# A change to a kernel

A Trainium2 kernel in raw Bass. Each change is traced through the code before it is run; then its result is given, and at the end why.

## The inputs

From the reference program:

~~~python
kernel_name = 'mk_gnn_resnorm_d4_gnn_r64_f388a5'
~~~

The reference program's inputs, by name, type and shape:

~~~text
x: float32 [50000, 256]
src: int32 [12500]
dst: int32 [12500]
edge_attr_64: float32 [12500, 64]
L0_gnn_W1: float32 [256, 8, 32]
L0_gnn_a_src1: float32 [8, 32]
L0_gnn_a_dst1: float32 [8, 32]
L0_gnn_b1: float32 [256]
L0_gnn_W2: float32 [256, 1, 256]
L0_gnn_a_src2: float32 [1, 256]
L0_gnn_a_dst2: float32 [1, 256]
L0_gnn_b2: float32 [256]
L1_gnn_Wq: float32 [256, 256]
L1_gnn_bq: float32 [256]
L1_gnn_Wk: float32 [256, 256]
L1_gnn_bk: float32 [256]
L1_gnn_Wv: float32 [256, 256]
L1_gnn_bv: float32 [256]
L2_gnn_W1: float32 [320, 256]
L2_gnn_b1: float32 [256]
L2_gnn_W2: float32 [256, 256]
L2_gnn_b2: float32 [256]
L2_gnn_Wg: float32 [320, 256]
L2_gnn_bg: float32 [256]
L2_gnn_gamma: float32 [256]
L2_gnn_beta: float32 [256]
L3_gnn_W_in: float32 [256, 256]
L3_gnn_b_in: float32 [256]
L3_gnn_W_out: float32 [256, 256]
L3_gnn_b_out: float32 [256]
~~~

## The kernel

This version passes the check below. Parts that the changes do not touch are left out, as marked.

~~~python
import itertools
from contextlib import ExitStack, contextmanager
import numpy as np
import concourse.bass as bass
from concourse import mybir
P = 128
F32 = mybir.dt.float32
I32 = mybir.dt.int32
ALU = mybir.AluOpType
ACT = mybir.ActivationFunctionType
AXX = mybir.AxisListType.X
BIG = 1e30
# ... lines 13 to 15 left out
class Stage:
    count = 0
    def __init__(self, nc):
        self.nc, self.sems, self.ctx = nc, [], ExitStack()
        Stage.count += 1
        self.tag = f"s{Stage.count}_"
    def __enter__(self):
        return self
    def sb(self, name, shape, dt=F32, n=None):
        if n is None:
            return self.ctx.enter_context(self.nc.sbuf_tensor(self.tag + name, shape, dt))
        return [self.ctx.enter_context(self.nc.sbuf_tensor(f"{self.tag}{name}{i}", shape, dt)) for i in range(n)]
    def ps(self, name, n):
        return [self.ctx.enter_context(self.nc.psum_tensor(f"{self.tag}{name}{i}", [P, 512], F32)) for i in range(n)]
    def sem(self, name, n=None):
        got = [self.nc.alloc_semaphore(self.tag + (name if n is None else f"{name}{i}")) for i in range(n or 1)]
        self.sems += got
        return got[0] if n is None else got
    def __exit__(self, *e):
        self.ctx.close()
# ... lines 36 to 38 left out
def upto(sems, u, j, back=0, inc=1):
    n = len(sems)
    assert back <= n
    return sems[(u - back) % n], (j + 1 if u >= back else j + 0) * inc
class Chain:
    def __init__(self, eng, sem, per=None, turn=0):
        self.eng, self.sem, self.per = eng, sem, per
        self.base, self.k = (0 if per is None else turn * per), 0
    def __call__(self, ins):
        ins.then_inc(self.sem, 1)
        self.k += 1
    def wait(self):
        self.eng.wait_ge(self.sem, self.base + self.k)
    def close(self):
        assert self.k == self.per, (self.k, self.per)
def heads(ap, h):
    return ap.rearrange("p (h j) -> p h j", h=h)
def col(ap, t):
    return ap[:, bass.ds(t, 1)]
def tile_of(tab, t):
    return tab[bass.ds(t, 1)].rearrange("o p d -> (o p) d")
class Net:
    def __init__(self, nc, a, ctx, edge_ctx):
        self.nc, self.a = nc, a
# ... lines 63 to 68 stand in the diff
        assert T % 4 == 0 and T <= P and C == 2 and self.N < OFF_TABLE
        dram = lambda name, shape, dt=F32: nc.dram_tensor(name, shape, dt).ap()
        self.proj_dst = dram("proj_dst", [T, P, D])
        self.out1 = dram("out1", [2 * R, D])
        self.x1 = dram("x1", [2 * R, D])
        self.x2 = dram("x2", [2 * R, D])
        self.msg = dram("msg", [T, P, D])
        self.x3 = dram("x3", [T, P, D])
        self.h = dram("h", [2 * R, D])
        self.h2 = dram("h2", [2 * R, D])
        self.eq_tab = dram("eq_tab", [T, P, P])
        self.ends = dram("ends", [T, 2, D])
        self.rep = dram("rep", [self.N, 1], I32)
        sb = lambda name, shape, dt=F32: ctx.enter_context(nc.sbuf_tensor(name, shape, dt))
        self.w12 = sb("w12", [P, C, D])
        self.w_in = sb("w_in", [P, C, D])
        self.w_out = sb("w_out", [P, C, D])
# ... lines 86 to 95 left out
        self.table_row = sb("table_row", [P, T], I32)
# ... lines 97 to 113 left out
        self.att2 = sb("att2", [P, 2, D])
# ... lines 115 to 122 left out
        self.first = sb("first", [T, P])
# ... lines 124 to 131 left out
        self.dots2 = sb("dots2", [P, 5, T])
# ... lines 133 to 137 left out
class Segments:
    def __init__(self, net, st, H):
        T = net.T
        self.net, self.T = net, T
        self.fwd = st.sb("seg_fwd", [T, H * P])
        self.bwd = st.sb("seg_bwd", [T, H * P])
        self.diag = st.sb("seg_diag", [T, 2, H, T])
        self.ends = st.sb("seg_ends", [T, 2, H])
        self.cross = st.sb("seg_cross", [T, 2, H])
        self.ask = st.sem("seg_ask")
        self.got = st.sem("seg_got")
        self.bank = st.ps("seg_bank", 4)
        self.asked = 0
        self.given = 0
    def cross_pe(self, pe, n, is_max):
        T, net, nc, bank = self.T, self.net, self.net.nc, self.bank
# ... lines 154 to 164 left out
        mm.then_inc(self.got, 1)
    def _ask(self, ch):
# ... lines 167 to 169 left out
        ch.eng.wait_ge(self.got, self.asked)
    def sum_dve(self, ch, tot, val, n):
        T, net, nc, m = self.T, self.net, self.net.nc, n * P
# ... lines 173 to 187 left out
        for buf, i, mask in ((self.fwd, 0, net.first), (self.bwd, 1, net.last)):
# ... lines 189 to 194 left out
        T, net, nc, m = self.T, self.net, self.net.nc, n * P
# ... lines 196 to 225 left out
def setup(net):
    nc, a, T, D, H, C, N, R = net.nc, net.a, net.T, net.D, net.H, net.C, net.N, net.R
    with Stage(nc) as st:
# ... lines 229 to 264 left out
        bank = st.ps("setup_bank", 4)
        block = st.ctx.enter_context(nc.Block())
# ... lines 267 to 280 left out
        def _(sp):
            with nc.allow_non_contiguous_dma("three biases as columns, once"):
                for dst, src in loads:
                    sp.dma_start(dst, src).then_inc(loaded, 16)
# ... lines 285 to 333 left out
        def _(act):
            act.wait_ge(transposed, 1)
            for m in range(C):
                mv = nc.scalar.activation(w1t[:, m, :], bank[m][:, 0:D], ACT.Copy)
            mv.then_inc(w1t_ready, 1)
            act.wait_ge(transposed, 2)
            for c in range(C):
                mv = nc.scalar.activation(net.w12[:, c, :], bank[2 + c][:, 0:D], ACT.Copy)
            mv.then_inc(w12_ready, 1)
        @block.vector
        def _(dve):
# ... lines 345 to 378 left out
            for k in range(2):
# ... lines 380 to 385 left out
                V.tensor_copy(net.att2[:, k, :], bank[1][:, 0:D]).then_inc(v_used, 1)
            dve.wait_ge(v_used, 2)
            for c in range(C):
                for k in range(2):
                    ch.wait()
                    ch(V.tensor_tensor(prod[:], net.w1s[:, c, 0:D], net.att2[:, 1 - k, :], ALU.mult))
# ... lines 392 to 396 left out
            ch(V.tensor_tensor(prod[:], net.att2[:, 0, :], net.att2[:, 1, :], ALU.add))
# ... lines 398 to 417 left out
            ch(V.tensor_scalar(net.first[:], key[:, 0:P], key[:, 1:2], None, ALU.is_equal))
# ... lines 419 to 421 left out
            for m in (net.first, net.last, net.is_rep):
# ... lines 423 to 428 left out
            for pen, m in ((net.pen_lower, net.lower), (net.pen_upper, net.upper), (net.pen_same, net.same),
                           (net.pen_first, net.first), (net.pen_last, net.last)):
# ... lines 431 to 461 left out
def ln_stats(net, dve, chain, j, S, ready, parts, var, slots=None):
# ... lines 463 to 486 left out
    return net.nc.scalar.activation(out, x, ACT.Identity, bias=s[:, 12 + i:13 + i], scale=s[:, 20 + i:21 + i])
def normed(net, out, x, s, i):
    return net.nc.vector.tensor_scalar(out, x, s[:, 2 * i:2 * i + 1], s[:, 20 + i:21 + i], ALU.subtract, ALU.mult)
def load_store(eng, turns, n, load, store):
    for u in range(n):
        load(0, u)
    with eng.Fori(0, turns - 1) as j:
        for u in range(n):
            store(j, u)
            load(j + 1, u)
# ... lines 497 to 502 left out
def gather(net, out, table, index):
    return net.nc.gpsimd.indirect_dma_start(out, None, table, bass.IndirectOffsetOnAxis(index, 0))
class Unmet:
    G, POWERS, POWERED = 2, 4, 8
    def __init__(self, net, ctx, tag, units):
        nc = net.nc
        self.net, self.nc, self.D, self.C, self.N, self.tag, self.ctx = net, nc, net.D, net.C, net.N, tag, ctx
        self.rows = self.G * P
        self.units = units
        G, C, D = self.G, net.C, net.D
# ... lines 513 to 525 left out
    def sb(self, name, shape, n=None):
        if n is None:
            return self.ctx.enter_context(self.nc.sbuf_tensor(f"{self.tag}_{name}", shape, F32))
        return [self.ctx.enter_context(self.nc.sbuf_tensor(f"{self.tag}_{name}{i}", shape, F32)) for i in range(n)]
    def sem(self, name):
        return self.nc.alloc_semaphore(f"{self.tag}_{name}")
    def at(self, j, u, lag):
        j, u = j + (u - lag) // 2, (u - lag) % 2
        return (j, u) if not isinstance(j, int) or 0 <= 2 * j + u < self.units else None
    @staticmethod
    def past(eng, sem, value):
        if not isinstance(value, int) or value > 0:
            eng.wait_ge(sem, value)
# ... lines 539 to 582 left out
        V.tensor_scalar(s[:, 28:30], s[:, 25:28:2], EPS, None, ALU.add).then_inc(self.var3_ready, 1)
        ch.close()
    def third_norm(self, dve, j, u):
        s = self.S[u]
        dve.wait_ge(self.dev3, j * 2 + (u + 1))
        self.past(dve, self.x3_free, j * 2 + (u - 1))
        for g in range(self.G):
            nm = self.nc.vector.tensor_scalar(self.X3[u][:, g, :], self.Z[u][:, g, :], s[:, 24 + 2 * g:25 + 2 * g], s[:, 32 + g:33 + g],
                                              ALU.subtract, ALU.mult)
        nm.then_inc(self.x3_ready, 1)
    def pow_1(self, gp, j, u):
        hold(self.net, gp, self.scales_in, j * 2 + (u + 1))
        n = self.POWERS
        first = self.POWERED + 4 - n
        self.nc.gpsimd.tensor_tensor(self.S[u][:, first:first + n], self.S[u][:, 8 - n:8], self.net.neg_half[:, 0:n], ALU.pow).then_inc(self.scaled, 1)
    def pow_3(self, gp, j, u):
        s = self.S[u]
# ... lines 600 to 609 stand in the diff
        self.HT = self.sb("ht", [P, C, G * P])
        self.xt_in = [self.sem(f"xt_loaded{u}") for u in range(2)]
        self.stored = [self.sem(f"stored{u}") for u in range(2)]
        self.ht_ready, self.out_made, self.w_made, self.w_ready, self.var5_ready, self.var5_eps, self.dev5, self.o_ready = (
            self.sem(n) for n in ("ht_ready", "out_made", "w_made", "w_ready", "var5_ready", "var5_eps", "dev5", "o_ready"))
        self.x3_free = self.w_made
# ... lines 616 to 624 stand in the diff
        sp.dma_start(self.XT[u][:], self.net.a["x_t"][:, bass.ds(row, self.rows)].rearrange("(c p) n -> p c n", p=P)).then_inc(self.xt_in[u], 16)
    def store(self, sp, j, u):
        sp.wait_ge(self.o_ready, j * 2 + (u + 1))
        if isinstance(j, int) and 2 * j + u == self.units - 1:
            sp.wait_ge(self.stored[1 - u], (j + 1) * 16)
        row = self.first_row(j, u)
        sp.dma_start(self.net.a["out"][bass.ds(row, self.rows), :].rearrange("(g p) d -> p g d", p=P), self.W[u][:]).then_inc(self.stored[u], 16)
    def project(self, pe, j, u):
        pe.wait_ge(self.xt_in[u], (j + 1) * 16)
        self.past(pe, self.u_ready, j * 2 + u)
        for g in range(self.G):
            for c in range(self.C):
                mm = self.nc.tensor.matmul(self.pr[:, g * self.D:(g + 1) * self.D], self.XT[u][:, c, g * P:(g + 1) * P], self.net.w12[:, c, :],
                                           start=c == 0, stop=c == self.C - 1)
        mm.then_inc(self.projected, 1)
    def hidden(self, pe, j, u):
        pe.wait_ge(self.x3t_ready, j * 2 + (u + 1))
# ... lines 642 to 675 left out
    def add_out(self, dve, j, u):
        V = self.nc.vector
        dve.wait_ge(self.out_made, j * 2 + (u + 1))
        self.past(dve, self.stored[u], j * 16)
# ... lines 680 to 689 left out
    PIECES = 4
    def turn_sp(self, sp, j, u, gap):
        if v := self.at(j, u, -2):
            self.load(sp, *v)
        gap()
        gap()
        if v := self.at(j, u, 5):
            self.store(sp, *v)
        gap()
        gap()
    def turn_pe(self, pe, j, u, gap):
        if v := self.at(j, u, 0):
            self.project(pe, *v)
        gap()
        if v := self.at(j, u, 3):
            self.transpose(pe, *v)
        gap()
        if v := self.at(j, u, 4):
            self.out_project(pe, *v)
        gap()
        if v := self.at(j, u, 3):
            self.hidden(pe, *v)
        gap()
    def turn_act(self, act, j, u):
        if v := self.at(j, u, 4):
            self.silu(act, *v)
        if v := self.at(j, u, 3):
            self.move_x3(act, *v)
        if v := self.at(j, u, 1):
            self.scales(act, *v)
        if v := self.at(j, u, 5):
            self.square_w(act, *v)
        if v := self.at(j, u, 0):
            self.square_u(act, *v)
        if v := self.at(j, u, 5):
            self.last_norm(act, *v)
    def turn_dve(self, dve, j, u, gap):
# ... lines 727 to 729 left out
        gap()
# ... lines 731 to 734 left out
        gap()
# ... lines 736 to 739 left out
        gap()
# ... lines 741 to 744 left out
        gap()
    def turn_gp(self, gp, j, u, gap):
        gap()
        gap()
        if v := self.at(j, u, 5):
            self.pow_5(gp, *v)
        if v := self.at(j, u, 2):
            self.pow_3(gp, *v)
        if v := self.at(j, u, 0):
            self.pow_1(gp, *v)
        gap()
        gap()
class Sources(Unmet):
    POWERS, POWERED = 6, 44
    def __init__(self, net, ctx):
        super().__init__(net, ctx, "s", net.T // 2)
        G, D = self.G, net.D
        self.X1 = self.sb("x1_rows", [P, G, D], 2)
        self.X2 = self.sb("x2_rows", [P, G, D], 2)
        self.H = self.sb("h_rows", [P, G, D], 2)
        self.HB = self.sb("h_biased", [P, G, D])
        self.b_in = self.sb("b_in_rows", [P, D])
        self.x1_out, self.x2_out, self.h_out = ([self.sem(f"{n}_stored{u}") for u in range(2)] for n in ("x1", "x2", "h"))
        self.x_rows_ready, self.h_ready, self.h_biased = self.sem("x_rows_ready"), self.sem("h_ready"), self.sem("h_biased_ready")
        self.b_in_loaded = self.sem("b_in_loaded")
    def banks(self, tp, hh):
        self.tp, self.hh = tp, hh
    def rows_of(self, tab, j, u):
        row = self.net.R + (2 * j + u) * self.rows
        return tab[row:row + self.rows, :].rearrange("(g p) d -> p g d", p=P)
# ... lines 775 to 782 left out
        net, D = self.net, self.D
# ... lines 784 to 813 left out
def project1(net):
    nc, a, D, C, T, H, R = net.nc, net.a, net.D, net.C, net.T, net.H, net.R
    NX, NH, AHEAD = 6, 4, 4
    with Stage(nc) as st:
        src = Sources(net, st.ctx)
# ... lines 819 to 825 left out
        got, k_in, hs_out, hd_out, eq_out = (st.sem(f"a_{n}", m) for n, m in (
# ... lines 827 to 829 left out
        hds, hss = (st.ps(f"a_ps_{n}", 2) for n in ("d", "s"))
        tps, prs = st.ps("a_ps", 2)
        src.banks(*st.ps("a_ps_rows", 2))
        TURNS = src.units + 5
        past = src.past
        block = st.ctx.enter_context(nc.Block())
        @block.sync
        def _(sp):
# ... lines 838 to 841 left out
            def store_tile(t):
                if 0 <= t < T:
                    sp.wait_ge(hs_ready, t + 1)
                    sp.dma_start(net.out1[R + t * P:R + (t + 1) * P, :], HS[t % NH][:]).then_inc(hs_out[t % NH], 16)
# ... lines 846 to 852 left out
            for i in range(TURNS):
# ... lines 854 to 865 left out
            for u in range(2):
                for done in (src.x1_out[u], src.x2_out[u], src.h_out[u]):
                    sp.wait_ge(done, 16 * (src.units // 2))
        @block.gpsimd
        def _(gp):
            def get(t):
                if t < T:
                    past(gp, tp_made, t - NX + 1)
                    for i in range(2):
                        gather(net, X[t % NX][:, i, :], a["x"], net.index[:, t, i:i + 1]).then_inc(got[t % NX], 16)
            for t in range(AHEAD):
                get(t)
            for i in range(TURNS):
# ... lines 879 to 886 left out
        def _(pe):
            def transposes(t):
                if t < T:
                    pe.wait_ge(got[t % NX], 32 * (t // NX + 1))
# ... lines 891 to 912 left out
            for i in range(TURNS):
# ... lines 914 to 923 left out
        def _(act):
# ... lines 925 to 936 left out
            for i in range(TURNS):
# ... lines 938 to 953 left out
        def _(dve):
# ... lines 955 to 975 left out
            for i in range(TURNS):
# ... lines 977 to 992 left out
def softmax(net, layer):
    nc, T, H = net.nc, net.T, net.H
# ... lines 995 to 997 left out
    with Stage(nc) as st:
# ... lines 999 to 1004 left out
        bank = st.ps("sm_bank", 4)
# ... lines 1006 to 1009 left out
        block = st.ctx.enter_context(nc.Block())
        @block.tensor
        def _(pe):
            if layer == 2:
                for k in range(5):
                    mm = nc.tensor.transpose(bank[k // 4][0:T, k % 4 * P:(k % 4 + 1) * P], net.dots2[:, k, :], net.ident[:])
# ... lines 1016 to 1107 left out
            def _(gp):
                for t in range(T):
                    nc.gpsimd.indirect_dma_start(net.rep, bass.IndirectOffsetOnAxis(net.index[:, t, 2:3], 0), net.index[:, t, 3:4], None,
                                                 bounds_check=net.N - 1, oob_is_err=False).then_inc(reps_out, 16)
                gp.wait_ge(reps_out, 16 * T)
def following(n, j, u):
    return (j, u + 1) if u + 1 < n else (j + 1, 0)
def turns_ahead(eng, turns, first, turn):
    first(0)
# ... lines 1117 to 1119 left out
def gat1(net):
    nc, D, T, R, H = net.nc, net.D, net.T, net.R, net.H
    G, NB = 2, 4
    N = T // G
    with Stage(nc) as st:
# ... lines 1125 to 1133 left out
        ends_out, stored = (st.sem(f"b_{n}", m) for n, m in (("ends_stored", 3), ("out1_stored", 3)))
        ends_in, scattered, msg_ready, summed, o_ready, reps_in, rows_chain, dots_chain = (st.sem(f"b_{n}") for n in (
            "ends_loaded", "scattered", "messages_ready", "summed", "out1_ready", "reps_loaded", "rows_chain", "dots_chain"))
        sums = st.ps("b_sums", 2)
        past = Unmet.past
        two = lambda bank: bank[:, :].rearrange("p (g d) -> p g d", g=G)
        tiles = lambda tab, k: tab[k * G * P:(k + 1) * G * P, :].rearrange("(g p) d -> p g d", p=P)
        block = st.ctx.enter_context(nc.Block())
        @block.sync
        def _(sp):
            def load(k):
                if k < N:
                    past(sp, summed, k - NB + 1)
                    sp.dma_start(EQ[k % NB][:], net.eq_tab[k * G:(k + 1) * G, :, :].rearrange("g p e -> p g e")).then_inc(eq_in[k % NB], 16)
                    past(sp, msg_ready, k - NB + 1)
                    sp.dma_start(X[k % NB][:, :, 0, :], tiles(net.out1[R:2 * R, :], k)).then_inc(x_in[k % NB], 16)
                    sp.dma_start(X[k % NB][:, :, 1, :], net.proj_dst[k * G:(k + 1) * G, :, :].rearrange("g p d -> p g d")).then_inc(x_in[k % NB], 16)
            for k in range(N):
                load(k)
        @block.scalar
        def _(act):
            for k in range(N):
                act.wait_ge(o_ready, k + 1)
                act.dma_start(net.ends[k * G:(k + 1) * G, :, :].rearrange("g r d -> r g d"), O[k % 3][0:2, :, :]).then_inc(ends_out[k % 3], 16)
                act.dma_start(tiles(net.out1, k), O[k % 3][:]).then_inc(stored[k % 3], 16)
            for u in range(3):
                act.wait_ge(ends_out[u], 16 * len(range(u, N, 3)))
            act.dma_start(EF[:], net.ends[:, :, :]).then_inc(ends_in, 16)
        @block.gpsimd
        def _(gp):
            for t in range(T):
                gather(net, net.rep_i[:, t:t + 1], net.rep, net.index[:, t, 0:1]).then_inc(reps_in, 16)
            gp.wait_ge(o_ready, N + 1)
            for u in range(3):
                gp.wait_ge(stored[u], 16 * len(range(u, N, 3)))
            for k, index in enumerate((net.bound_row, net.first_row)):
                nc.gpsimd.indirect_dma_start(net.out1, bass.IndirectOffsetOnAxis(index[:, 0:1], 0), O[N % 3][0:T, 0, :], None,
                                             bounds_check=2 * R - 1, oob_is_err=False).then_inc(scattered, 16)
                gp.wait_ge(scattered, 16 * (k + 1))
        @block.tensor
        def _(pe):
            for k in range(N + 1):
                past(pe, o_ready, k - 1)
                if k == N:
                    pe.wait_ge(ends_in, 16)
                    nc.tensor.matmul(sums[k % 2][0:T, 0:D], net.upper[:], EF[:, 0, :], start=True, stop=True).then_inc(summed, 1)
                else:
                    pe.wait_ge(eq_in[k % NB], 16 * (k // NB + 1))
                    pe.wait_ge(msg_ready, k + 1)
                    for g in range(G):
                        mm = nc.tensor.matmul(sums[k % 2][:, g * D:(g + 1) * D], EQ[k % NB][:, g, :], M[k % 2][:, g, 0, :], start=True, stop=True)
                    mm.then_inc(summed, 1)
        @block.vector
        def _(dve):
# ... lines 1188 to 1198 left out
            def join(k):
                if 0 <= k <= N:
                    dve.wait_ge(summed, k + 1)
                    past(dve, stored[k % 3], 16 * (k // 3))
# ... lines 1203 to 1209 left out
            for i, (w, at) in enumerate(((0, 5 * H), (H, 2 * H))):
# ... lines 1211 to 1214 left out
                dots(V.tensor_reduce(net.dots2[:, 1 + 2 * i:3 + 2 * i, :], prod[:].rearrange("p k h t -> p k t h"), AXX, ALU.add))
# ... lines 1216 to 1219 left out
            ch = Chain(dve, rows_chain)
            dve.wait_ge(reps_in, 16 * T)
            ch(V.tensor_copy(net.src_rep[:], net.rep_i[:]))
            ch(V.tensor_scalar(behind[:], net.pos[:], float(R), None, ALU.add))
            ch.wait()
            ch(V.tensor_scalar(is_dst[:], net.src_rep[:], 0.0, None, ALU.is_ge))
            ch.wait()
            ch(V.tensor_tensor(net.src_rep[:], net.src_rep[:], behind[:], ALU.subtract))
            ch.wait()
            ch(V.tensor_tensor(net.src_rep[:], net.src_rep[:], is_dst[:], ALU.mult))
            ch.wait()
            ch(V.tensor_tensor(net.src_rep[:], net.src_rep[:], behind[:], ALU.add))
            ch.wait()
            ch(V.tensor_copy(net.table_row[:], net.src_rep[:]))
            join(N)
def gather_out1(net):
# ... lines 1236 to 1259 stand in the diff
    N = T // G
    with Stage(nc) as st:
        EQ = st.sb("d_equal", [P, G, P], n=NB)
        O = st.sb("d_out1", [P, G, D], n=NB)
        X = st.sb("d_x", [P, G, D], n=NB)
        A = st.sb("d_agg", [P, G, D], n=2)
        XT = st.sb("d_xt", [P, C, G * P], n=2)
        Y = st.sb("d_y", [P, G, D], n=3)
        S = st.sb("d_small", [P, 32], n=2)
        EF = st.sb("d_ends", [T, 2, D])
        eq_in, o_in, x_in = (st.sem(f"d_{n}", NB) for n in ("eq_loaded", "out1_loaded", "x_gathered"))
        ends_out, stored = (st.sem(f"d_{n}", m) for n, m in (("ends_stored", 2), ("x1_stored", 3)))
        (ends_in, scattered, cleared, weighted_ready, summed, agg_ready, b_ready, tp_made, xt_ready, projected, y_ready, chain, var, dev, shift, x1_ready) = (
            st.sem(f"d_{n}") for n in ("ends_loaded", "scattered", "x_cleared", "weighted", "summed", "agg_ready", "x_biased", "transposed", "xt_ready",
                                       "projected", "y_ready", "dve_chain", "var_ready", "dev_ready", "shift_ready", "x1_ready"))
        sums, tps, prs = (st.ps(f"d_ps_{n}", 2) for n in ("sums", "t", "p"))
        TURNS = N + 5
        past = Unmet.past
        tiles = lambda tab, k: tab[k * G * P:(k + 1) * G * P, :].rearrange("(g p) d -> p g d", p=P)
        two = lambda bank: bank[:, :].rearrange("p (g d) -> p g d", g=G)
        def rows(k):
            return (P, G) if k < N else (T, 1)
        block = st.ctx.enter_context(nc.Block())
        @block.sync
        def _(sp):
            def load(k):
                if k < N:
                    past(sp, summed, k - NB + 1)
                    sp.dma_start(EQ[k % NB][:], net.eq_tab[k * G:(k + 1) * G, :, :].rearrange("g p e -> p g e")).then_inc(eq_in[k % NB], 16)
                    past(sp, agg_ready, k - NB + 1)
                    sp.dma_start(O[k % NB][:], tiles(net.out1, k)).then_inc(o_in[k % NB], 16)
# ... lines 1291 to 1294 left out
            def store(k):
                if 0 <= k < N:
                    sp.wait_ge(x1_ready, k + 1)
                    sp.dma_start(tiles(net.x1, k), Y[k % 3][:]).then_inc(stored[k % 3], 16)
            for k in range(2):
                load(k)
            for i in range(TURNS):
                load(i + 2)
# ... lines 1303 to 1309 left out
        def _(gp):
            def get(k):
                if k <= N:
                    past(gp, y_ready, k - NB + 1)
                if k < N:
                    for g in range(G):
                        t = k * G + g
                        gather(net, X[k % NB][:, g, :], a["x"], net.index[:, t, 1:2]).then_inc(x_in[k % NB], 16)
# ... lines 1318 to 1322 left out
            def power(k):
                if 0 <= k <= N:
                    p, w = rows(k)
# ... lines 1326 to 1332 left out
            for i in range(TURNS):
# ... lines 1334 to 1336 left out
            for u in range(3):
                gp.wait_ge(stored[u], 16 * len(range(u, N, 3)))
# ... lines 1339 to 1343 left out
        def _(pe):
            def total(k):
                if k <= N:
# ... lines 1347 to 1350 left out
                    else:
                        pe.wait_ge(weighted_ready, k + 1)
                        for g in range(G):
                            mm = nc.tensor.matmul(sums[k % 2][:, g * D:(g + 1) * D], EQ[k % NB][:, g, :], net.out1_src[:, k * G + g, :], start=True, stop=True)
                        mm.then_inc(summed, 1)
            def transposes(k):
                if 0 <= k <= N:
                    p, w = rows(k)
# ... lines 1359 to 1364 left out
            def project(k):
                if 0 <= k <= N:
                    p, w = rows(k)
# ... lines 1368 to 1373 left out
            for i in range(TURNS):
# ... lines 1375 to 1378 left out
        def _(act):
# ... lines 1380 to 1386 left out
            def norm(k):
                if 0 <= k <= N:
                    p, w = rows(k)
# ... lines 1390 to 1394 left out
            for i in range(TURNS):
# ... lines 1396 to 1398 left out
        def _(dve):
# ... lines 1400 to 1421 left out
            def bias(k):
                if 0 <= k <= N:
                    p, w = rows(k)
# ... lines 1425 to 1427 left out
            def join(k):
                if 0 <= k <= N:
                    p, w = rows(k)
# ... lines 1431 to 1435 left out
                    past(dve, stored[k % 3], 16 * (k // 3))
# ... lines 1437 to 1448 left out
            for i in range(TURNS):
# ... lines 1450 to 1453 left out
def project_qkv(net):
    nc, D, C, T, H = net.nc, net.D, net.C, net.T, net.H
    U, TURNS = 4, T // 4
    with Stage(nc) as st:
# ... lines 1458 to 1466 left out
        idx, got, tp, xt, pr, kv, qk, sc = (st.sem(f"e_{n}", U) for n in (
            "index_ready", "gathered", "transposed", "xt_ready", "projected", "kv_ready", "product_ready", "scored"))
        tps, qvs, kps = (st.ps(f"e_ps_{n}", 2) for n in ("t", "qv", "k"))
        block = st.ctx.enter_context(nc.Block())
        @block.sync
        def _(sp):
            for k, name in enumerate(("bq", "bv", "bk")):
                sp.dma_start(bias[:, k, :], net.a[name].partition_broadcast(P)).then_inc(bias_in, 16)
        @block.gpsimd
        def _(gp):
            with gp.Fori(0, TURNS) as j:
                for u in range(U):
                    hold(net, gp, *upto(tp, u, j, back=U))
                    nc.gpsimd.tensor_copy(I[u][:, 0:1], col(net.table_row, j * U + u)).then_inc(idx[u], 1)
                    nc.gpsimd.tensor_copy(I[u][:, 1:2], col(net.dst_row, j * U + u)).then_inc(idx[u], 1)
                    hold(net, gp, *upto(idx, u, j, inc=2))
                    for i in range(2):
                        gather(net, X[u][:, i, :], net.x1, I[u][:, i:i + 1]).then_inc(got[u], 16)
        @block.tensor
        def _(pe):
            def transposes(j, u):
                b = u % 2
                pe.wait_ge(*upto(got, u, j, inc=32))
# ... lines 1490 to 1508 left out
            turns_ahead(pe, TURNS, lambda j: transposes(j, 0), turn)
        @block.scalar
        def _(act):
# ... lines 1512 to 1526 left out
            turns_ahead(act, TURNS, lambda j: move(j, 0), turn)
        @block.vector
        def _(dve):
            V = nc.vector
            dve.wait_ge(bias_in, 48)
            with dve.Fori(0, TURNS) as j:
# ... lines 1533 to 1546 left out
def attend(net):
    nc, D, T, R, H = net.nc, net.D, net.T, net.R, net.H
    G, NB = 2, 4
    N = T // G
    with Stage(nc) as st:
# ... lines 1552 to 1558 left out
        ends_out, stored = (st.sem(f"f_{n}", m) for n, m in (("ends_stored", 2), ("x2_stored", 4)))
        ends_in, scattered, msg_ready, summed, y_ready, chain, var, dev, shift, x2_ready = (st.sem(f"f_{n}") for n in (
            "ends_loaded", "scattered", "messages_ready", "summed", "y_ready", "dve_chain", "var_ready", "dev_ready", "shift_ready", "x2_ready"))
        sums = st.ps("f_sums", 2)
        TURNS = N + 3
        past = Unmet.past
        tiles = lambda tab, k: tab[k * G * P:(k + 1) * G * P, :].rearrange("(g p) d -> p g d", p=P)
        two = lambda bank: bank[:, :].rearrange("p (g d) -> p g d", g=G)
        def rows(k):
            return (P, G) if k < N else (T, 1)
        block = st.ctx.enter_context(nc.Block())
        @block.sync
        def _(sp):
            def load(k):
                if k < N:
                    past(sp, summed, k - NB + 1)
                    sp.dma_start(EQ[k % NB][:], net.eq_tab[k * G:(k + 1) * G, :, :].rearrange("g p e -> p g e")).then_inc(eq_in[k % NB], 16)
                    past(sp, y_ready, k - NB + 1)
                    sp.dma_start(X[k % NB][:], tiles(net.x1, k)).then_inc(x_in[k % NB], 16)
# ... lines 1578 to 1581 left out
            def store(k):
                if 0 <= k < N:
                    sp.wait_ge(x2_ready, k + 1)
                    sp.dma_start(tiles(net.x2, k), Y[k % 4][:]).then_inc(stored[k % 4], 16)
            for k in range(3):
                load(k)
            for i in range(TURNS):
                load(i + 3)
# ... lines 1590 to 1596 left out
        def _(gp):
            for k in range(N + 1):
                p, w = rows(k)
                s = S[k % 2]
                gp.wait_ge(var, k + 1)
                nc.gpsimd.tensor_tensor(s[0:p, 20:20 + w], s[0:p, 16:16 + w], net.neg_half[0:p, 0:w], ALU.pow).then_inc(dev, 1)
                gp.wait_ge(dev, k + 1)
                nc.gpsimd.tensor_tensor(s[0:p, 22:22 + w], s[0:p, 18:18 + w], s[0:p, 20:20 + w], ALU.mult).then_inc(shift, 1)
            gp.wait_ge(x2_ready, N + 1)
            for u in range(4):
                gp.wait_ge(stored[u], 16 * len(range(u, N, 4)))
            for k, index in enumerate((net.bound_row, net.first_row)):
                nc.gpsimd.indirect_dma_start(net.x2, bass.IndirectOffsetOnAxis(index[:, 0:1], 0), Y[N % 4][0:T, 0, :], None,
                                             bounds_check=R - 1, oob_is_err=False).then_inc(scattered, 16)
                gp.wait_ge(scattered, 16 * (k + 1))
        @block.tensor
        def _(pe):
            for k in range(N + 1):
                past(pe, y_ready, k - 1)
                if k == N:
                    pe.wait_ge(ends_in, 16)
                    nc.tensor.matmul(sums[k % 2][0:T, 0:D], net.upper[:], EF[:, 0, :], start=True, stop=True).then_inc(summed, 1)
                else:
                    pe.wait_ge(eq_in[k % NB], 16 * (k // NB + 1))
                    pe.wait_ge(msg_ready, k + 1)
                    for g in range(G):
                        mm = nc.tensor.matmul(sums[k % 2][:, g * D:(g + 1) * D], EQ[k % NB][:, g, :], M[k % 2][:, g, :], start=True, stop=True)
                    mm.then_inc(summed, 1)
        @block.scalar
        def _(act):
            for k in range(N + 1):
                p, w = rows(k)
                act.wait_ge(shift, k + 1)
                if k < N:
                    act.wait_ge(ends_out[k % 2], 16 * (k // 2 + 1))
                for g in range(w):
                    mv = nc.scalar.activation(Y[k % 4][0:p, g, :], Y[k % 4][0:p, g, :], ACT.Identity, bias=S[k % 2][0:p, 22 + g:23 + g],
                                              scale=S[k % 2][0:p, 20 + g:21 + g])
                mv.then_inc(x2_ready, 1)
        @block.vector
        def _(dve):
# ... lines 1638 to 1646 left out
            def join(k):
                if 0 <= k <= N:
                    p, w = rows(k)
# ... lines 1650 to 1653 left out
                    past(dve, stored[k % 4], 16 * (k // 4))
# ... lines 1655 to 1673 left out
def mlp(net):
    nc, a, D, C, T, R, DE = net.nc, net.a, net.D, net.C, net.T, net.R, net.DE
    G, NB = 2, 3
    N = T // G
    with Stage(nc) as st:
# ... lines 1679 to 1697 left out
        got, attr_in, eq_in, x2_in = (st.sem(f"g_{n}", NB) for n in ("gathered", "attr_loaded", "eq_loaded", "x2_loaded"))
# ... lines 1699 to 1705 left out
        tps, hds, gts, crs, sums, t3s, hhs = st.ps("g_bank", 7)
        TURNS = N + 5
        past = Unmet.past
        def rows(k):
# ... lines 1710 to 1713 left out
        block = st.ctx.enter_context(nc.Block())
        @block.sync
        def _(sp):
            def load(k):
                if k < N:
                    past(sp, gate_made, k - NB + 1)
                    sp.dma_start(A[k % NB][0:DE, :], a["edge_attr_t"][:, k * G * P:(k + 1) * G * P]).then_inc(attr_in[k % NB], 16)
                    past(sp, summed, k - NB + 1)
                    sp.dma_start(EQ[k % NB][:], net.eq_tab[k * G:(k + 1) * G, :, :].rearrange("g p e -> p g e")).then_inc(eq_in[k % NB], 16)
                    past(sp, b_ready, k - NB + 1)
                    past(sp, y_ready, k - NB + 1)
                    sp.dma_start(X2[k % NB][:], tiles(net.x2, k)).then_inc(x2_in[k % NB], 16)
# ... lines 1726 to 1739 left out
            for k in range(2):
                load(k)
            for i in range(TURNS):
                load(i + 2)
# ... lines 1744 to 1754 left out
        def _(gp):
            def get(k):
                if k < N:
                    past(gp, tp_made, k - NB + 1)
                    for g in range(G):
                        gather(net, X[k % NB][:, g, :], net.x2, net.table_row[:, k * G + g:k * G + g + 1]).then_inc(got[k % NB], 16)
# ... lines 1761 to 1765 left out
            def pow_1(k):
                if 0 <= k <= N:
                    p, w = rows(k)
# ... lines 1769 to 1771 left out
            def pow_2(k):
                if 0 <= k <= N:
                    p, w = rows(k)
# ... lines 1775 to 1786 left out
            for i in range(TURNS):
# ... lines 1788 to 1802 left out
        def _(pe):
            def transposes(k):
                if k < N:
                    pe.wait_ge(got[k % NB], 32 * (k // NB + 1))
# ... lines 1807 to 1856 left out
            def transposes_3(k):
                if 0 <= k <= N:
                    p, w = rows(k)
# ... lines 1860 to 1865 left out
            def hidden_rows(k):
                if 0 <= k <= N:
                    p, w = rows(k)
# ... lines 1869 to 1875 left out
            for i in range(TURNS):
# ... lines 1877 to 1884 left out
        def _(act):
            def silu(k):
                if 0 <= k <= N:
                    p, w = rows(k)
# ... lines 1889 to 1897 left out
            def move_x3(k):
                if 0 <= k <= N:
                    p, w = rows(k)
# ... lines 1901 to 1917 left out
            def norm(k):
                if 0 <= k <= N:
                    p, w = rows(k)
# ... lines 1921 to 1928 left out
            for i in range(TURNS):
# ... lines 1930 to 1936 left out
        def _(dve):
            V = nc.vector
            def bias_rows(k):
                if 0 <= k <= N:
                    p, w = rows(k)
# ... lines 1942 to 1944 left out
            def bias_x2(k):
                if 0 <= k <= N:
                    p, w = rows(k)
# ... lines 1948 to 1951 left out
            def third(k):
                if 0 <= k <= N:
                    p, w = rows(k)
# ... lines 1955 to 1973 left out
            def join(k):
                if 0 <= k <= N:
                    p, w = rows(k)
# ... lines 1977 to 2011 left out
            for i in range(TURNS):
                bias_rows(i - 4)
                bias_x2(i - 1)
                third(i - 2)
                join(i - 1)
                message(i)
def places(T, gaps):
    at = {}
    for s in range(STEPS):
        g0, g1 = gaps * s // STEPS, gaps * (s + 1) // STEPS
        for t in range(T):
            at[g0 + t * (g1 - g0 - 9) // T] = (s, t)
        at[g1 - 5] = (s, T)
    assert len(at) == STEPS * (T + 1)
    return at
def diffuse(net):
    nc, D, T, R = net.nc, net.D, net.T, net.R
# ... lines 2029 to 2035 stand in the diff
        M = st.sb("i_messages", [P, D], n=NM)
        EQ = st.sb("i_equal", [P, P], n=NM)
        Y = st.sb("i_y", [P, D], n=NY)
        EF = st.sb("i_ends", [T, 2, D])
        B = st.sb("i_bound", [T, D])
        scale = st.sb("i_scale", [P, STEPS, T])
        acc_in, got, eq_in, stored = st.sem("i_acc_loaded", T // CHUNK), st.sem("i_gathered", NM), st.sem("i_eq_loaded", NM), st.sem("i_stored", NY)
        scale_ready, summed, added, ends_in, scattered, copied = (
            st.sem(f"i_{n}") for n in ("scale_ready", "summed", "added", "ends_loaded", "scattered", "copied"))
        assert T % NM == 0 and T % NY == 0 and T % CHUNK == 0
        TURNS = dn.units + 5
        GAPS = TURNS * dn.PIECES
        at = places(T, GAPS)
        nth = lambda s, t: s * (T + 1) + t + 1
        block = st.ctx.enter_context(nc.Block())
        def summed_before(eng, q):
# ... lines 2052 to 2054 left out
        def _(sp):
# ... lines 2056 to 2059 left out
            def store(s, t):
                q = s * T + t
                sp.wait_ge(added, nth(s, t))
                sp.dma_start(tabs[(s + 1) % 2][t * P:(t + 1) * P, :], Y[q % NY][:]).then_inc(stored[q % NY], 16)
            def load_ends(s):
                for b in range(NY):
                    sp.wait_ge(stored[b], 16 * (T // NY) * (s + 1))
                sp.dma_start(EF[:], tabs[(s + 1) % 2][0:R, :].rearrange("(t p) d -> t p d", p=P)[:, 0:2, :]).then_inc(ends_in, 16)
            n = itertools.count()
            def gap():
                i = next(n)
                if i in at and at[i][1] < T:
                    load_eq(at[i][0] * T + at[i][1] + AHEAD)
                if i - 2 in at and at[i - 2][1] < T:
                    store(*at[i - 2])
                    if at[i - 2][1] == T - 1:
                        load_ends(at[i - 2][0])
            for u in range(2):
                dn.load(sp, 0, u)
            for q in range(AHEAD):
                load_eq(q)
            for i in range(TURNS):
                dn.turn_sp(sp, i // 2, i % 2, gap)
            for u in range(2):
                sp.wait_ge(dn.stored[u], 16 * (dn.units // 2))
        @block.gpsimd
        def _(gp):
            def get(q):
# ... lines 2088 to 2093 left out
                gather(net, M[q % NM][:], tabs[s % 2], net.table_row[:, t:t + 1]).then_inc(got[q % NM], 16)
# ... lines 2095 to 2098 left out
            n, fetched, upto_q = itertools.count(), 0, AHEAD
            def gap():
                nonlocal fetched, upto_q
                i = next(n)
                if i - 1 in at:
                    s, t = at[i - 1]
                    if t == T:
                        put_bound(s)
                    upto_q = min((s + 1) * T if t < T else STEPS * T, s * T + t + AHEAD + 1)
                for k in range(2):
                    if fetched < upto_q:
                        get(fetched)
                        fetched += 1
            for i in range(TURNS):
                dn.turn_gp(gp, i // 2, i % 2, gap)
            gp.wait_ge(scattered, 16 * STEPS)
        @block.tensor
        def _(pe):
            def total(s, t):
# ... lines 2118 to 2120 left out
                if t == T:
                    pe.wait_ge(ends_in, 16 * (s + 1))
                    nc.tensor.matmul(banks[r % 4][0:T, 0:D], net.upper[:], EF[:, 0, :], start=True, stop=True).then_inc(summed, 1)
                else:
                    pe.wait_ge(eq_in[q % NM], 16 * (q // NM + 1))
                    pe.wait_ge(got[q % NM], 16 * (q // NM + 1))
                    nc.tensor.matmul(banks[r % 4][:, 0:D], EQ[q % NM][:], M[q % NM][:], start=True, stop=True).then_inc(summed, 1)
            n = itertools.count()
            def gap():
                i = next(n)
                if i in at:
                    total(*at[i])
            for i in range(TURNS):
                dn.turn_pe(pe, i // 2, i % 2, gap)
        @block.scalar
        def _(act):
            for c in range(T // CHUNK):
                act.dma_start(acc[:, c * CHUNK:(c + 1) * CHUNK, :],
                              net.h[c * CHUNK * P:(c + 1) * CHUNK * P, :].rearrange("(t p) d -> p t d", p=P)).then_inc(acc_in[c], 16)
            for c in range(4):
                rows = slice(R + c * (R // 4), R + (c + 1) * (R // 4))
                act.dma_start(net.h2[rows, :], net.h[rows, :]).then_inc(copied, 16)
            for i in range(TURNS):
                dn.turn_act(act, i // 2, i % 2)
        @block.vector
        def _(dve):
            V = nc.vector
            def add(s, t):
                q, r = s * T + t, nth(s, t) - 1
                dve.wait_ge(summed, r + 1)
                if t == T:
                    if s:
                        dve.wait_ge(scattered, 16 * s)
                    V.tensor_tensor(B[:], banks[r % 4][0:T, 0:D], EF[:, 1, :], ALU.add).then_inc(added, 1)
                else:
                    if s == 0 and t % CHUNK == 0:
                        dve.wait_ge(acc_in[t // CHUNK], 16)
                    if q >= NY:
                        dve.wait_ge(stored[q % NY], 16 * (q // NY))
                    V.scalar_tensor_tensor(Y[q % NY][:], banks[r % 4][:, 0:D], scale[:, s, t:t + 1], acc[:, t, :], ALU.mult, ALU.add).then_inc(added, 1)
            n = itertools.count()
            def gap():
                i = next(n)
                if i - 1 in at:
                    add(*at[i - 1])
# ... lines 2166 to 2168 left out
            for i in range(TURNS):
                dn.turn_dve(dve, i // 2, i % 2, gap)
    return tabs[STEPS % 2]
def output(net, tab):
    nc, a, D, C, T, N = net.nc, net.a, net.D, net.C, net.T, net.N
    G, NB = 2, 4
    U = T // G
    with Stage(nc) as st:
# ... lines 2177 to 2186 left out
        tps, prs = (st.ps(f"j_ps_{n}", 2) for n in ("t", "p"))
        TURNS = U + 4
        past = Unmet.past
        two = lambda bank: bank[:, :].rearrange("p (g d) -> p g d", g=G)
        tiles = lambda rows, k: rows[k * G * P:(k + 1) * G * P, :].rearrange("(g p) d -> p g d", p=P)
        block = st.ctx.enter_context(nc.Block())
        @block.sync
        def _(sp):
            def load(k):
                if k < U:
                    past(sp, tp_made, k - NB + 1)
                    sp.dma_start(A[k % NB][:], tiles(tab, k)).then_inc(a_in[k % NB], 16)
                    past(sp, y_ready, k - NB + 1)
                    sp.dma_start(X[k % NB][:], tiles(net.x3.rearrange("t p d -> (t p) d"), k)).then_inc(x_in[k % NB], 16)
            for k in range(U):
                load(k)
        @block.gpsimd
        def _(gp):
# ... lines 2205 to 2214 left out
            for i in range(TURNS):
# ... lines 2216 to 2220 left out
        def _(pe):
# ... lines 2222 to 2237 left out
            for i in range(TURNS):
# ... lines 2239 to 2241 left out
        def _(act):
# ... lines 2243 to 2260 left out
            for i in range(TURNS):
# ... lines 2262 to 2265 left out
        def _(dve):
# ... lines 2267 to 2282 left out
            for i in range(TURNS):
# ... lines 2284 to 2286 left out
def build(nc, a):
    with ExitStack() as ctx:
        with ExitStack() as edge_ctx:
            net = Net(nc, a, ctx, edge_ctx)
            setup(net)
            with nc.sbuf_tensor("scores_1", [P, 7 * net.H, net.T], F32) as net.scores:
# ... lines 2293 to 2295 left out
            with nc.sbuf_tensor("scores_2", [P, 2, net.T], F32) as net.scores, nc.sbuf_tensor("out1_src", [P, net.T, net.D], F32) as net.out1_src:
# ... lines 2297 to 2299 left out
            with nc.sbuf_tensor("scores_3", [P, net.H, net.T], F32) as net.scores, nc.sbuf_tensor("v_edge", [P, net.T, net.D], F32) as net.v_edge:
# ... lines 2301 to 2307 left out
    N, E = x.shape[0], src.shape[0]
    T = -(-E // (P - 1))
# ... lines 2310 to 2313 left out
    before = np.concatenate([np.full((1, 1), -1, dst.dtype), key[:-1, -1:]])
# ... lines 2315 to 2353 left out
~~~

## The check

Each version is built for the chip and then run in the instruction-level simulator with its race detector on. The run must end, and the outputs must be finite and agree with the reference within bounds. A version can fail by a data race, a semaphore race, a deadlock, NaN or inf, wrong values, a read of memory that it has not written, or a refusal by the build. The simulator fills memory that was never written with NaN and refuses most reads of bytes that still belong to an earlier tile. The race detector takes semaphore waits and drains, with what follows from them, as order. Queue order serves between TensorE's matmuls and transposes, except in the row-tile case below; on another engine it does not order a compute instruction's write after an earlier compute instruction's read, whatever the distance. It also counts as data races, when nothing orders them, two engines on one PSUM bank and 32-partition quadrant, reads included; two matmuls from different row tiles of one tiling mode into one bank and quadrant; and two Pool instructions in which different Q7 cores both read or both write the same 16 partitions, the cores being counted from each operand's start partition. A wait on an engine's compute instruction covers its earlier compute instructions. Most reads of SBUF or PSUM bytes last written under another tensor's name are refused, padding included.

## Change 1, to the kernel above

~~~diff
--- before.py
+++ after.py
@@ -63,6 +63,7 @@
         self.N, self.D = a["x"].shape
         self.T = T = a["key_rows"].shape[0]
         self.R = R = T * P
+        self.early = 36
         self.H, self.DE = 8, a["edge_attr_t"].shape[0]
         D, H = self.D, self.H
         self.C = C = D // P
@@ -600,10 +601,13 @@
         hold(self.net, gp, self.var3_ready, j * 2 + (u + 1))
         self.nc.gpsimd.tensor_tensor(s[:, 32:34], s[:, 28:30], self.net.neg_half[:, 0:2], ALU.pow).then_inc(self.dev3, 1)
 class Dense(Unmet):
-    def __init__(self, net, ctx):
-        units = -(-net.N // (self.G * P))
+    @classmethod
+    def all_units(cls, net):
+        return -(-net.N // (cls.G * P))
+    def __init__(self, net, ctx, tag, first, units):
         assert units % 2 == 0 and net.N >= self.G * P
-        super().__init__(net, ctx, "n", units)
+        super().__init__(net, ctx, tag, units)
+        self.first = first
         G, C, D = self.G, net.C, net.D
         self.XT = self.sb("xt", [P, C, G * P], 2)
         self.W = self.sb("w", [P, G, D], 2)
@@ -616,9 +620,7 @@
     def banks(self, pr, tp, hd, op):
         self.pr, self.tp, self.hd, self.op = pr, tp, hd, op
     def first_row(self, j, u):
-        if isinstance(j, int):
-            return min((2 * j + u) * self.rows, self.N - self.rows)
-        return j * (2 * self.rows) + u * self.rows
+        return min((self.first + 2 * j + u) * self.rows, self.N - self.rows)
     def load(self, sp, j, u):
         self.past(sp, self.projected, j * 2 + (u - 1))
         row = self.first_row(j, u)
@@ -1236,24 +1238,59 @@
     nc, D, T = net.nc, net.D, net.T
     CHUNK = 10
     with Stage(nc) as st:
+        dn = Dense(net, st.ctx, "m", 0, net.early)
+        dn.banks(*st.ps("m_bank", 4))
         J = st.sb("c_junk", [P, D], n=2)
-        got = st.sem("c_gathered", T // CHUNK)
+        got = st.sem("c_gathered", CHUNK)
         dot = st.sem("c_dot_ready")
-        assert T % CHUNK == 0
+        TURNS = dn.units + 5
+        GAPS = TURNS * dn.PIECES
+        at = {t * (GAPS - CHUNK) // T: t for t in range(T)}
+        assert len(at) == T
         past = Unmet.past
         block = st.ctx.enter_context(nc.Block())
+        def none():
+            pass
+        @block.sync
+        def _(sp):
+            for u in range(2):
+                dn.load(sp, 0, u)
+            for i in range(TURNS):
+                dn.turn_sp(sp, i // 2, i % 2, none)
+            for u in range(2):
+                sp.wait_ge(dn.stored[u], 16 * (dn.units // 2))
         @block.gpsimd
         def _(gp):
-            for t in range(T):
-                past(gp, dot, t - CHUNK + 1)
-                gather(net, net.out1_src[:, t, :], net.out1, net.table_row[:, t:t + 1]).then_inc(got[t % CHUNK], 16)
+            n = itertools.count()
+            def gap():
+                i = next(n)
+                if i in at:
+                    t = at[i]
+                    past(gp, dot, t - CHUNK + 1)
+                    gather(net, net.out1_src[:, t, :], net.out1, net.table_row[:, t:t + 1]).then_inc(got[t % CHUNK], 16)
+            for i in range(TURNS):
+                dn.turn_gp(gp, i // 2, i % 2, gap)
+        @block.tensor
+        def _(pe):
+            for i in range(TURNS):
+                dn.turn_pe(pe, i // 2, i % 2, none)
+        @block.scalar
+        def _(act):
+            for i in range(TURNS):
+                dn.turn_act(act, i // 2, i % 2)
         @block.vector
         def _(dve):
-            for t in range(T):
-                dve.wait_ge(got[t % CHUNK], 16 * (t // CHUNK + 1))
-                past(dve, dot, t - 1)
-                nc.vector.tensor_tensor_reduce(J[t % 2][:], net.out1_src[:, t, :], net.att2[:, 0, :], 1.0, 0.0, ALU.mult, ALU.add,
-                                               net.dots2[:, 0, t:t + 1]).then_inc(dot, 1)
+            n = itertools.count()
+            def gap():
+                i = next(n) - 4
+                if i in at:
+                    t = at[i]
+                    dve.wait_ge(got[t % CHUNK], 16 * (t // CHUNK + 1))
+                    past(dve, dot, t - 1)
+                    nc.vector.tensor_tensor_reduce(J[t % 2][:], net.out1_src[:, t, :], net.att2[:, 0, :], 1.0, 0.0, ALU.mult, ALU.add,
+                                                   net.dots2[:, 0, t:t + 1]).then_inc(dot, 1)
+            for i in range(TURNS):
+                dn.turn_dve(dve, i // 2, i % 2, gap)
 def gat2(net):
     nc, a, D, C, T, R = net.nc, net.a, net.D, net.C, net.T, net.R
     G, NB = 2, 3
@@ -2029,7 +2066,7 @@
     tabs = [net.h, net.h2]
     NM, NY, AHEAD, CHUNK = 10, 5, 8, 10
     with Stage(nc) as st:
-        dn = Dense(net, st.ctx)
+        dn = Dense(net, st.ctx, "n", net.early, Dense.all_units(net) - net.early)
         dn.banks(*st.ps("n_bank", 4))
         banks = st.ps("i_bank", 4)
         acc = st.sb("i_acc", [P, T, D])
~~~

### Trace

1. The hunks in order.
   - `Net` gains `self.early = 36`, a plain integer.
   - `Dense` gains `all_units` and takes `tag, first, units`. `self.first` is set.
   - `first_row` is now `min((self.first + 2 * j + u) * self.rows, self.N - self.rows)` for every j.
   - `gather_out1` gains `Dense(net, st.ctx, "m", 0, net.early)`, four PSUM banks `m_bank`, a `got` of CHUNK semaphores, a gap schedule, and blocks for sync, tensor and scalar. The gathers and dot products move into gaps.
   - `diffuse` builds its `Dense` with `first = 36` and the remaining units.

2. Sizes first. `C == 2` gives D = 256, and `rows = 256`. The old `got` had `T // CHUNK` entries and was indexed with `t % CHUNK`, up to 9, so the passing code needs T // 10 >= 10. With T % 4 == 0, T % 10 == 0 and T <= 128, T is 100 or 120. `got` therefore shrinks or stays at 10, and index 9 is legal.

3. Is the row partition complete? The early units are 0..35, rows 0..9215. The late units begin at (36 + 0) * 256 = 9216 and end at the old last unit, clamped to N - 256. The union is the old set. All callers run python ranges (`i // 2, i % 2`), so j is an integer and dropping the runtime form costs nothing. `assert units % 2 == 0` keeps its parity, since 36 is even and the old total was even. Closed, provided N exceeds 9216 by enough, which step 10 takes up.

4. The early schedule on the sync queue. TURNS = 41. Loads 0 and 1 come first; turn 0 loads unit 2 after `projected` reaches 1, and turn 33 loads unit 35. Turn 34 asks for unit 36, which `at` refuses because `2 * j + u < self.units` fails. Stores run from turn 5 (unit 0) to turn 40 (unit 35). Unit 35 is j = 17, u = 1: it waits for `stored[0]` at 18 * 16 = 288. The closing waits ask for 16 * 18 = 288 on both, which equals the 18 stores per parity. No stall and no missing store.

5. The gap map. GAPS = 41 * 4 = 164, and `t * (GAPS - CHUNK) // T` is t * 154 // T. For T = 100 the keys are 0, 1, 3, 4, ..., with t = 50 at 77 and t = 99 at 152. For T = 120 they are 0, 1, 2, 3, ..., with t = 119 at 152. The step exceeds 1, so the keys are distinct and the assertion holds. `turn_gp` and `turn_dve` each call `gap()` four times per turn. The Pool side reaches 163, past 152, and the Vector side reaches 152 + 4 = 156 < 164. All T gathers and all T dots are issued.

6. Can Pool and Vector wait on each other? The gather of t waits for `dot >= t - 9`, hence dots 0..t-10. For T = 120, ten tiles span about 12.8 gaps; the gather of t sits at gap g, and dot t-10 at about g - 13 + 4 = g - 9, two turns earlier. For T = 100 the distance is about 11 gaps. Forward, dot t at gap g + 4 needs a gather issued one whole turn earlier. Vector in turn K-2 needs Pool work of that turn at most under the lag structure, and `diffuse` uses the same turn functions. Each edge goes to an earlier turn, so the added waits close no cycle. The left-out lines of `turn_dve` cannot be checked beyond that.

7. Semaphore and slot safety of the moved pair. For t = 10, `got[0]` receives its second 16 only after `dot >= 1`, and dot 0 had waited for `got[0] >= 16`. So no two DMAs fill one count, the hazard the Trainium skill's DMA page names for two in-flight DMAs on one semaphore. For t = 99, slot 9 is waited to 160, ten increments of 16. `J[t % 2]` is rewritten after `dot >= t - 1`, which covers the instruction that wrote it for t - 2. Each gather writes its own `out1_src[:, t, :]`. `dot` is incremented only by Vector, in order. Ordered.

8. Who writes what the early `Dense` reads? `x_t` is an input. `w12` is written in `setup` (`net.w12[:, c, :]`), and `w_in` and `w_out` are allocated with `ctx`; their loads are in left-out lines. `Sources` already runs the `Unmet` stages in `project1`, before this point. `net.out1` and `table_row` come from `gat1`, unchanged. The `m` tensors are separate from the `n` ones, each stage writing its own before reading by the same turn functions. Does another writer of `out` collide? Early stores finish under the closing waits within the stage; `output`, which runs after `diffuse`, comes later still.

9. Resources. PSUM: the stage held no bank and now holds four of eight, by the same four roles as `n_bank`. No second user shares them. Semaphores: `Unmet.sem` allocates through `nc` directly and not into `Stage.sems`, so a second `Dense` may add some two dozen that stay held. Beside `diffuse` (10 to 12 + 10 + 10 + 5 + 6, about 42) and `Sources`, a rough sum is under the 256 on the core, of which some are reserved. SBUF: `out1_src` takes 100 or 120 KiB per partition; `gat2` lives beside it with EQ 3, O 6, X 6, A 4, XT 4, Y 6 KiB and 2 KiB of `d_ends`, 31 KiB. The visible early parts are XT 4, W 4, HT 2, J 2 KiB, plus X3 and Z at 4 each, 20 KiB with a few left out. `diffuse` fits an equal `i_acc` plus `Dense` plus 22 KiB of its own. The full total cannot be formed, but the comparison is favourable.

10. `diffuse` loses 36 turns, or 144 gaps. `places` needs g1 - g0 - 9 >= T per step for distinct keys, else `assert len(at) == STEPS * (T + 1)` refuses at build. N is 50000 by the input list, but STEPS is in left-out lines. At one tile per gap the logic still holds: the gather fetches to t + 8 one gap after total(t), needing `summed` through about t - 2, and Y slot q waits for the store of q - 5, issued about four gaps earlier. Density alone causes no deadlock; only the assertion remains unprovable.

11. Weighing. The riskiest new access is the gather into `out1_src` with `got[t % CHUNK]`, closed by `past(gp, dot, t - CHUNK + 1)` together with the Vector wait on `got`. The residual doubts are the gap assertion in `places` and SBUF room, both build refusals resting on unseen lines. No fault follows from the printed lines, so a pass is forecast.

Verdict before the run: it passes the check (chance of passing: 80 in 100).

### Result

The version passed the check. It also gave the right result on a Trainium2 chip.

## Why change 1 passed

A near version deadlocked:

~~~text
DeadlockException: Deadlock detected!
simulate(): machine quiescent with 5 timeline(s) still parked — deadlock:
  The program has branches, so an instruction said to be still to come may never run.
  Core 0: SP is stuck at I-13859 (UnconditionalBranch, just after kernel.py:633): m_stored1 (Sem140) is 272 and must be >= 288. Everything found on this core that adds to it has run; SP I-10263 (DMACopy, kernel.py:633) is the last in program order.
[cut]
~~~

From that version to this one:

~~~diff
--- before.py
+++ after.py
@@ -1244,5 +1244,5 @@
         got = st.sem("c_gathered", CHUNK)
         dot = st.sem("c_dot_ready")
-        TURNS = dn.units + 4
+        TURNS = dn.units + 5
         GAPS = TURNS * dn.PIECES
         at = {t * (GAPS - CHUNK) // T: t for t in range(T)}
~~~

The easiest place to break was the length of the new software pipeline in `gather_out1`. `self.early = 36` gives 36 units. In `turn_sp` a unit is stored under `self.at(j, u, 5)`, five turns after its number, so unit 35 is stored in turn 40. `TURNS = dn.units + 5` is 41, turns 0 to 40, and that turn exists.

The closing wait `sp.wait_ge(dn.stored[u], 16 * (dn.units // 2))` asks for 16 * 18 = 288 on each parity.

The near version had `TURNS = dn.units + 4`, turns 0 to 39. Its last store was unit 34, an even one. Odd units 1 to 33 gave 17 stores, 17 * 16 = 272. The message reads `m_stored1` "is 272 and must be >= 288" and says everything that adds to it has run. The stuck instruction is likely that closing wait; the message places it just after the store's DMA.

The rule comes from the code: the loop needs the units plus the largest lag. The moved gathers hold because `past(gp, dot, t - CHUNK + 1)` keeps one DMA per `got` semaphore in flight. The near version on a chip: not run.

The trace in hindsight. The forecast was right. Step 4 decided it: 41 turns, unit 35 stored in turn 40, 18 stores per parity against a wait for 288. The near run confirms that count by its failure at 272. Steps 5 and 7 recount correctly.

Step 9 is false where it gives `diffuse` "22 KiB of its own": M 10, EQ 5, Y 5, EF 2 and B 1 make 23 KiB, before `scale`. Step 8 is incomplete where it says that `net.out1` comes from `gat1`: its rows from R on are first stored in `project1`, which is unchanged too.

Steps 8 to 10 rested partly on left-out lines: the loads of `w_in` and `w_out`, the full SBUF total, and STEPS for `places`. Step 6 leaned on left-out lines of `turn_dve`. The pass settles for this input that the build fits, that the assertion in `places` holds and that no wait cycle arises.

To carry over. When a software pipeline is started in a new place with its own turn count, check that the turns are at least the units plus the largest lag, and count the last stage's semaphore increments against the closing wait.
